# A change to a kernel

A Trainium2 kernel in raw Bass. Each change is traced through the code before it is run; then its result is given, and at the end why.

## The inputs

The reference program's inputs, by name, type and shape:

~~~text
x: float32 [4, 512, 288]
cond_1152: float32 [4, 288]
L0_cond_P: float32 [288, 64]
L0_cond_W: float32 [2016, 288]
L0_cond_b: float32 [2016]
L1_cond_W_qkv: float32 [288, 864]
L1_cond_b_qkv: float32 [864]
L1_cond_W_proj: float32 [288, 288]
L1_cond_b_proj: float32 [288]
L1_cond_W_fc1: float32 [288, 1152]
L1_cond_b_fc1: float32 [1152]
L1_cond_W_fc2: float32 [1152, 288]
L1_cond_b_fc2: float32 [288]
L1_cond_W_ada: float32 [288, 1728]
L1_cond_b_ada: float32 [1728]
L2_cond_w_qkv: float32 [288, 864]
L2_cond_b_qkv: float32 [864]
L2_cond_w_proj: float32 [288, 288]
L2_cond_b_proj: float32 [288]
L2_cond_qn_g: float32 [18]
L2_cond_qn_b: float32 [18]
L2_cond_kn_g: float32 [18]
L2_cond_kn_b: float32 [18]
L2_cond_w1: float32 [288, 1152]
L2_cond_b1: float32 [1152]
L2_cond_w2: float32 [1152, 288]
L2_cond_b2: float32 [288]
L2_cond_w_ada: float32 [288, 1728]
L2_cond_b_ada: float32 [1728]
L3_cond_w_adaln: float32 [288, 1728]
L3_cond_b_adaln: float32 [1728]
L3_cond_w_qkv: float32 [288, 864]
L3_cond_b_qkv: float32 [864]
L3_cond_w_proj: float32 [288, 288]
L3_cond_b_proj: float32 [288]
L3_cond_w_gate: float32 [288, 4]
L3_cond_w1: float32 [4, 288, 1152]
L3_cond_b1: float32 [4, 1152]
L3_cond_w2: float32 [4, 1152, 288]
L3_cond_b2: float32 [4, 288]
~~~

## The kernel

This version passes the check below. Parts that the changes do not touch are left out, as marked.

~~~python
from contextlib import ExitStack
import numpy as np
import concourse.bass as bass
from concourse import mybir
F32 = mybir.dt.float32
F32R = mybir.dt.float32r
ALU = mybir.AluOpType
ACT = mybir.ActivationFunctionType
AX = mybir.AxisListType.X
B, N, C = 4, 512, 288
H, HD = 16, 18
FF = 4 * C
D = 64
LAYERS = 3
EXPERTS = (1, 1, 4)
TT = N // 128
FT = FF // 128
NM = 3
MROWS = (126, 126, 36)
SCALE = float(HD) ** -0.5
LN_EPS, QK_EPS = 1e-6, 1e-5
VW = HD + 1
PAIRS = [(j, 7 + j) for j in range(7)] + [(14, 15)]
ORDER = [h for pair in PAIRS for h in pair]
NP = len(PAIRS)
PASSES = ((0, 0), (1, 1), (0, 2), (1, 3), (2, 0), (3, 1), (4, 4))
KROWS = (128, 128, 128, 128, 96)
QR0, QR1, QR2, QROW = 0, HD, 2 * HD, 3 * HD
HALF = 64
PLACED = 16 * 12
STEPS = 4 * B
SQUARINGS, DEGREE = 14, 6
ROUNDS = DEGREE - 1 + SQUARINGS
EBASE = [sum(EXPERTS[:l]) for l in range(LAYERS + 1)]
BANK = ("ln", "q", "k", "v", "qtok", "ktok", "max", "proj")
PLAIN = (
    [(2, "ln", 1, 2), (4, "q", 1, 0), (5, "q", 1, 1), (6, "q", 1, 2), (7, "k", 1, 0)],
    [(0, "k", 1, 1), (3, "k", 1, 2), (4, "proj", -1, 0), (6, "proj", -1, 1)],
    [(0, "proj", -1, 2), (2, "proj", -1, 3), (4, "v", 1, 0), (6, "v", 1, 1)] + [(4 + t, "stats", 2, t) for t in range(TT)],
    [(0, "v", 1, 2), (0, "mean", 2, 0), (2, "v", 1, 3), (2, "scale", 2, 0), (3, "scale", 2, 1), (4, "ln", 2, 0),
     (6, "ln", 2, 1)])
NORMED = (
# ... lines 43 to 50 left out
def query_unit(i):
    return i // 8, 1 - i % 2, i % 8 // 2
def key_unit(u):
    return u % 4 // 2, u % 2, u // 4
def plan(layer, s):
    b, g = divmod(s, 4)
    out = [(1, "max", s + 1, 0)] if s + 1 < STEPS else []
    if s > 0:
        out += [(u, "out", s - 1, k) for k, u in enumerate((1, 2, 2, 3))]
    if s == STEPS - 2:
        out += [(2 * t, "stats2", 0, t) for t in range(TT)]
    if s == STEPS - 1:
        out += [(0, "mean2", 0, 0), (4, "scale2", 0, 0), (5, "scale2", 0, 1)]
    out += [(u, kind, b + d, k) for u, kind, d, k in (NORMED if layer == 1 else PLAIN)[g] if 0 <= b + d < B]
    return sorted(out, key=lambda x: x[0])
def prologue(layer):
    def norm(b):
        return [("stats", b, t) for t in range(TT)] + [("mean", b, 0), ("scale", b, 0), ("scale", b, 1)]
    out = (norm(0) if layer == 0 else []) + [("split", 0, 0)] + [("ln", 0, c) for c in range(3)] + [("zero", 0, 0)]
    if layer == 1:
        out += [(qk + kind, 0, t) for qk in "qk" for t in range(TT) for kind in ("tok", "var")]
    else:
        out += norm(1)
    out += [(qk, 0, i) for qk in "qk" for i in range(NM)] + [("v", 0, t) for t in range(TT)]
    return out + (norm(1) if layer == 1 else [])
def warm_up(layer):
    out = [(17, "max", 0, 0)] + [(2 + 2 * c, "ln", 1, c) for c in range(3 if layer == 1 else 2)]
    if layer == 1:
        at = 9
        for kind, t in [("q", t) for t in range(TT)] + [("k", 0), ("k", 1)]:
            out.append((at, kind + "tok", 1, t))
            at += 3
            if (kind, t) != ("k", 1):
                out.append((at, kind + "var", 1, t))
    return sorted(out, key=lambda x: x[0])
EPILOGUE = [("out", STEPS - 1, k) for k in range(4)] + [("proj", B - 1, t) for t in range(TT)]
def all_order(layer):
    seq = prologue(layer) + [x[1:] for x in warm_up(layer)]
    for s in range(STEPS):
        seq += [x[1:] for x in plan(layer, s)]
    return seq + EPILOGUE
def misc_order(layer):
    return [key for key in all_order(layer) if key[0] in BANK]
def norm_plan(layer, b, f):
    if f == 1 and EXPERTS[layer] > 1:
        return [("gate", b, 0)]
    if f >= 6 and b + 1 < B:
        return [("ln", b + 1, f - 6)]
    return []
def norm_order(layer):
    seq = [("ln", 0, c) for c in range(3)]
    for b in range(B):
        for f_ in range(FT):
            seq += norm_plan(layer, b, f_)
    return seq
def number(orders):
    out, n = [], 0
    for seq in orders:
        out.append({key: n + i for i, key in enumerate(seq)})
        n += len(seq)
    return out
def build(nc, a, out):
    with ExitStack() as ctx:
        def sb(name, shape, dt=F32, where=ctx):
            return where.enter_context(nc.sbuf_tensor(name, shape, dt))
        ps = ctx.enter_context(nc.psum_tensor("ps", [128, 8, 512], F32))
        gate_rows = nc.dram_tensor("gate_rows", (LAYERS, B, 2, C), F32).ap()
        X = sb("X", [128, B * TT, C])
        ident = sb("ident", [128, 128])
        ada = sb("ada", [128, LAYERS, 3, 4, B])
        stats = sb("stats", [128, TT, 6])
        mv = sb("mv", [128, TT, 2])
        var4 = sb("var4", [128, TT])
        rowt0 = sb("rowt0", [128, TT])
        rstd = sb("rstd", [128, TT])
        neghalf = sb("neghalf", [128, H])
        xn = sb("xn", [128, TT, C + 64])
        act32 = sb("act32", [128, 2, N])
        gbc = sb("gbc", [128, B, C])
        rowt = sb("rowt", [128, TT, C])
        p0 = ExitStack()
        Psb = sb("Psb", [128, 3, D], F32, p0)
        PTz = sb("PT", [128, C], F32, p0)
        PT = PTz[0:D, :]
# ... lines 135 to 139 left out
        WA = sb("WA", [128, LAYERS, 3, 6 * C], F32, p0)
# ... lines 141 to 144 left out
        T = Tz[0:D, :]
        GIz = sb("GI", [128, 2 * D], F32, p0)
        GI = GIz[0:D, :]
        below = sb("below", [D, D], F32, p0)
        RG = sb("RG", [D, 2, D], F32, p0)
        NB = sb("NB", [D, D], F32, p0)
        small = sb("small", [D, 2, 8], F32, p0)
        plushalf = sb("plushalf", [D, 1], F32, p0)
        RT = sb("RT", [D, D], F32, p0)
# ... lines 154 to 156 left out
        BB, EF = BBz[0:D], EFz[0:D]
        ident2 = sb("ident2", [128, D], F32, p0)
        XT = sb("XT", [128, 3, N], F32, p0)
        YTz = sb("YT", [128, B, N], F32, p0)
        YT = YTz[0:D]
# ... lines 162 to 166 left out
        pa = ExitStack()
        Q3 = sb("Q3", [128, 2, NP, N], F32R, pa)
        K3 = sb("K3", [128, 2, NP, N], F32R, pa)
        stage = sb("stage", [126, 2, 2, NM, N], F32R, pa)
        Pr = sb("Pr", [128, 2, 4, N], F32, pa)
        V = sb("V", [128, 2, TT, 320], F32, pa)
        HQ = sb("HQ", [128, 5, N], F32R, pa)
        WQ = sb("WQ", [128, 5, 3 * C], F32R, pa)
        mrow, onerow = HQ[96:100, 4, :], WQ[96:97, 4, 0:N]
        WP = sb("WP", [128, 4, C], F32, pa)
# ... lines 177 to 180 left out
        squares = sb("squares", [128, C], F32, pa)
        qkcol = sb("qkcol", [126, 2, NM, 2], F32, pa)
        vrow = sb("vrow", [128, C], F32, pa)
        prow = sb("prow", [128, C], F32, pa)
        negmax = sb("negmax", [128, 2, TT, 4], F32, pa)
        QN = sb("QN", [128, TT, C], F32, pa)
# ... lines 187 to 191 left out
        HM = sb("HM", [128, B, 5, N], F32R, pm)
# ... lines 193 to 196 left out
        G = sb("G", [128, 3, 2, N], F32R, pm)
# ... lines 198 to 208 left out
        def sem(name):
            return ctx.enter_context(nc.semaphore(name))
# ... lines 211 to 260 left out
        a_free = sem("a_free")
        b_full = sem("b_full")
        b_free = sem("b_free")
        av_done = sem("av_done")
# ... lines 265 to 268 left out
        mrow_in = sem("mrow_in")
        staged = sem("staged")
        qk_var = sem("qk_var")
        qk_sum = sem("qk_sum")
# ... lines 273 to 278 left out
        wg_in = sem("wg_in")
        wg_split = sem("wg_split")
        f_full = sem("f_full")
        f_free = sem("f_free")
        g_ready = sem("g_ready")
        g_used = sem("g_used")
        acc_full = sem("acc_full")
        acc_free = sem("acc_free")
        norm_full = sem("norm_full")
        norm_free = sem("norm_free")
        hm_ready = sem("hm_ready")
        logits = sem("logits")
        cw_exp = sem("cw_exp")
        phase_over = sem("phase_over")
        out_done = sem("out_done")
        qk_in = [sem(f"qk_in{j}") for j in range(NP)]
        ones_set = sem("ones_set")
        ones_in = sem("ones_in")
        MISC = number([misc_order(l) for l in range(LAYERS)])
        NORM = number([norm_order(l) for l in range(LAYERS)])
        held = []
        for l in range(LAYERS):
            held += [(l, "att", *k) for k in misc_order(l) if k[0] in ("ln", "q", "k")]
            held += [(l, "mlp", *k) for k in norm_order(l) if k[0] == "ln"]
        HELD = {k: i for i, k in enumerate(held)}
        def shared(l, key):
            first = [k for k in prologue(l) if k[0] in BANK]
            return 6 if tuple(key) in first and first.index(tuple(key)) % 2 else 7
        steps = [0]
        def step():
            steps[0] += 1
            return steps[0]
        pool_steps = [0]
        def pool_step():
            pool_steps[0] += 1
            return pool_steps[0]
        def phase_begin(eng, k):
            eng.wait_ge(phase_over, 5 * k)
        def phase_end(eng):
            eng.sem_inc(phase_over, 1)
        def parts(dst, c):
            if c < 2:
                return dst[:, c, :], dst[:, 2 + c, :], slice(0, 128)
            return dst[0:96, 4, :], dst[32:64, 4, :], slice(32, 64)
        def low_of(eng, kind, i, k, h):
            if kind == "ln":
                hi, lo, rows = parts(HQ, k)
                high = hi if k < 2 else HQ[32:64, 4, :]
                return eng.tensor_tensor(lo, act32[rows, h % 2, :], high.bitcast(F32), ALU.subtract)
            rows, qk = MROWS[k], "qk".index(kind)
            return eng.tensor_tensor(stage[0:rows, qk, 1, k, :], act32[0:rows, h % 2, :],
                                     stage[0:rows, qk, 0, k, :].bitcast(F32), ALU.subtract)
        def two_banks(l, key):
            first = [k for k in prologue(l) if k[0] in BANK]
            return key in first[1:] and all(k[0] in ("ln", "q", "k") for k in (key, first[first.index(key) - 1]))
        def low_engine(l, kind, i):
            return "vector" if l == 1 or (kind == "ln" and i == 0) else "pool"
        def bc3(ap, n):
            return ap.unsqueeze(1).broadcast_to([ap.shape[0], n, ap.shape[1]])
        block = ctx.enter_context(nc.Block())
        @block.sync
        def _(sp):
# ... lines 341 to 359 left out
            phase_end(sp)
            def load3(dst, src, landed):
                sp.dma_start(dst[:, 0:2, :], src[0:256, :].rearrange("(s p) n -> p s n", p=128)).then_inc(landed, 16)
                for r in range(3):
                    sp.dma_start(dst[32 * r:32 * r + 32, 2, :], src[256:C, :]).then_inc(landed, 16)
            def wide(src):
                return src.broadcast_to([128, C])
            for l in range(LAYERS):
                phase_begin(sp, 2 * l + 1)
                load3(RawQ, a["w_qkv"][l], wq_in)
                sp.dma_start(WP[:, :, :], a["w_proj"][l]).then_inc(wp_in, 16)
                sp.dma_start(qkcol[:, :, :, :], a["qkcol"][l]).then_inc(wp_in, 16)
                sp.dma_start(vrow[:, :], wide(a["vrow"][l:l + 1])).then_inc(wp_in, 16)
                sp.dma_start(prow[:, :], wide(a["prow"][l:l + 1])).then_inc(wp_in, 16)
                for i in range(2):
                    sp.dma_start(qkrow[:, i, :], wide(a["qkrow"][l, i:i + 1])).then_inc(wp_in, 16)
                for b in range(B):
                    sp.dma_start(gbc[:, b, :], wide(gate_rows[l, b, 0:1, :])).then_inc(gate_in, 16)
                sp.wait_ge(ones_set, l + 1)
                for half in range(2):
                    row = HALF * half + QROW
                    sp.dma_start(
                        K3[row:row + 1, :, :, :].rearrange("p z h n -> p (z h) n").bitcast(F32),
                        onerow.bitcast(F32).unsqueeze(1).broadcast_to([1, 2 * NP, N])).then_inc(ones_in, 16)
                def place(b, p, which=(0, 1)):
                    if b > 1:
                        sp.wait_ge(b_full, 16 * (STEPS * l + 4 * (b - 2) + p // 2 + 1))
                    for qk in which:
                        dst = (Q3, K3)[qk]
                        for half, h in enumerate(PAIRS[p]):
                            m, j = divmod(h, 7)
                            for r, part in ((QR0, 0), (QR1, 1 - qk), (QR2, qk)):
                                at = HALF * half + r
                                sp.dma_start(
                                    dst[at:at + HD, b % 2, p, :].bitcast(F32),
                                    stage[HD * j:HD * j + HD, qk, part, m, :].bitcast(F32)).then_inc(qk_in[p], 16)
                def place_max(s):
                    sp.wait_ge(misc_free, MISC[l]["max", s, 0] + 1)
                    for i in range(4):
                        row = HALF * (i % 2) + QROW
                        sp.dma_start(
                            Q3[row:row + 1, s // 4 % 2, 2 * (s % 4) + i // 2, :].bitcast(F32),
                            HQ[96 + i:97 + i, 4, :].bitcast(F32)).then_inc(mrow_in, 16)
                sp.wait_ge(staged, 6 * 4 * l + 3)
                for p in range(2):
                    place(0, p, (0,))
                sp.wait_ge(staged, 6 * (4 * l + 1))
                for p in range(2):
                    place(0, p, (1,))
                for p in range(2, NP):
                    place(0, p)
                place_max(0)
                for s in range(STEPS):
                    b, g = divmod(s, 4)
                    if g == 0 and b > 0:
                        place(b, 6)
                        place(b, 7)
                    if s + 1 < STEPS:
                        place_max(s + 1)
                    if b + 1 < B:
                        if g == 1:
                            sp.wait_ge(staged, 6 * (4 * l + b + 2))
                            place(b + 1, 0)
                            place(b + 1, 1)
                        if g == 2:
                            place(b + 1, 2)
                            place(b + 1, 3)
                        if g == 3:
                            place(b + 1, 4)
                            place(b + 1, 5)
                phase_end(sp)
                phase_begin(sp, 2 * l + 2)
                E = EXPERTS[l]
                for e in range(E):
                    for q in range(6):
                        n = 6 * (EBASE[l] + e) + q
                        if n >= 3:
                            sp.wait_ge(w_split, 2 * (n - 2))
                        if q < 2:
                            sp.dma_start(raw[:, n % 3, :], a[f"w1_{l}"][e, 128 * q:128 * q + 128, :]).then_inc(w_raw[n % 3], 16)
                        elif q == 2:
                            for r in range(3):
                                sp.dma_start(raw[32 * r:32 * r + 32, n % 3, :], a[f"w1_{l}"][e, 256:C, :]).then_inc(w_raw[n % 3], 16)
                        else:
                            k = 3 * (q - 3)
# ... lines 445 to 460 left out
        def wg_in_total(l):
            n = 0
            for k in range(l + 1):
                n += 1 + EXPERTS[k] + B + (4 if EXPERTS[k] > 1 else 0)
            return 16 * n
        def raw_total(n):
            return 16 * ((2, 2, 4)[n % 3] * (n // 6) + (1, 1, 3, 2, 2, 4)[n % 6])
        @block.gpsimd
        def _(pool):
# ... lines 470 to 488 left out
            def norm_root(i):
                pool.wait_ge(var_ready, i + 1)
                pool.tensor_scalar(var4[:, :], mv[:, :, 1], LN_EPS, None, ALU.add).then_inc(pool_done, 1)
                pool.wait_ge(pool_done, pool_step())
                pool.tensor_tensor(rstd[:, :], var4[:, :], neghalf[:, 0:TT], ALU.pow).then_inc(rstd_ready, 1)
                pool.wait_ge(rstd_ready, i + 1)
            def heads_of(qk):
                return rowt[:, :, :] if qk else QN[:, :, :]
            def per_head(x):
                return x.unsqueeze(2).broadcast_to([128, x.shape[1], HD])
            def center(qk, b, t):
                n = 2 * TT * b + TT * qk + t
                x = heads_of(qk)[:, t, :]
                pool.wait_ge(qk_sum, n + 1)
                pool.tensor_scalar(qstat[:, 1, t, :], qstat[:, 0, t, :], 1.0 / HD, None, ALU.mult).then_inc(pool_done, 1)
                pool.wait_ge(pool_done, pool_step())
                xh = x.rearrange("p (h e) -> p h e", e=HD)
                pool.tensor_tensor(xh, xh, per_head(qstat[:, 1, t, :]), ALU.subtract).then_inc(pool_done, 1)
                pool.wait_ge(pool_done, pool_step())
                if n > 0:
                    pool.wait_ge(qk_var, n)
                pool.tensor_tensor(squares[:, :], x, x, ALU.mult).then_inc(qk_sq, 1)
            def head_roots(qk, b, t):
                n = 2 * TT * b + TT * qk + t
                v, r = qstat[:, 2, t, :], qstat[:, 3, t, :]
                pool.wait_ge(qk_var, n + 1)
                pool.tensor_scalar(v, v, 1.0 / HD, QK_EPS, ALU.mult, ALU.add).then_inc(pool_done, 1)
                pool.wait_ge(pool_done, pool_step())
                if b == 0:
# ... lines 518 to 520 left out
                pool.wait_ge(pool_done, pool_step())
                x = heads_of(qk)[:, t, :].rearrange("p (h e) -> p h e", e=HD)
                pool.tensor_tensor(x, x, per_head(r), ALU.mult).then_inc(qn_ready, 1)
                pool.wait_ge(qn_ready, n + 1)
            for l in range(LAYERS):
# ... lines 526 to 531 left out
                for kind, b, k in all_order(l):
# ... lines 533 to 536 left out
                    if kind in ("ln", "q", "k") and low_engine(l, kind, b) == "pool":
                        pool.wait_ge(misc_free, MISC[l][kind, b, k] + 1)
                        low_of(pool, kind, b, k, HELD[l, "att", kind, b, k]).then_inc(act_split if kind == "ln" else staged, 1)
                        if kind == "ln":
                            pool.wait_ge(act_split, 3 * (4 * l + b) + k + 1)
                        else:
                            pool.wait_ge(staged, 6 * (4 * l + b) + 3 * "qk".index(kind) + k + 1)
                    if kind in ("qtok", "ktok") and b > 0:
                        center("qk".index(kind[0]), b, k)
# ... lines 546 to 563 left out
        def _(dve):
# ... lines 565 to 583 left out
            def reduce_gram(j):
                k, r, m = j % 2, small[:, j % 2, 0:1], small[:, j % 2, 2:3]
                row = ps[0:D, k, 0:2 * D]
                dve.wait_ge(bc_g, j + 1)
                dve.reciprocal(r, row[:, j:j + 1]).then_inc(dve_done, 1)
                dve.wait_ge(dve_done, step())
                dve.scalar_tensor_tensor(out=m, in0=GI[:, j:j + 1], scalar=r, in1=below[:, j:j + 1],
                                         op0=ALU.mult, op1=ALU.mult).then_inc(dve_done, 1)
                dve.wait_ge(dve_done, step())
                dve.scalar_tensor_tensor(out=GI[:, :], in0=row, scalar=m, in1=GI[:, :],
                                         op0=ALU.mult, op1=ALU.add).then_inc(gi_upd, 1)
                dve.tensor_copy(RG[:, k, :], row[:, 0:D]).then_inc(n2_ready, 1)
# ... lines 596 to 619 left out
            def skew_add():
                dve.wait_ge(skew_mm, 1)
                dve.tensor_tensor(Up[:, :, :], ps[0:D, 6, 0:B * D].rearrange("p (b j) -> p b j", b=B),
                                  bc3(bsk[:, :], B), ALU.add).then_inc(up_ready, 1)
            def skew_scale():
                dve.wait_ge(skew_t, 1)
                dve.wait_ge(up_ready, 1)
                dve.scalar_tensor_tensor(out=Up[:, :, :], in0=ps[0:D, 7, 0:B * D].rearrange("p (b j) -> p b j", b=B),
                                         scalar=-1.0, in1=Up[:, :, :], op0=ALU.mult, op1=ALU.add).then_inc(dve_done, 1)
                dve.wait_ge(dve_done, step())
                sc = 2.0 ** -SQUARINGS
                for i, x in enumerate((sc, -sc)):
                    dve.tensor_scalar(BB[:, i, :, :], Up[:, :, :], x, None, ALU.mult).then_inc(skew_done, 1)
                    dve.tensor_scalar(EF[:, 0, i, :, :], Up[:, :, :], x / DEGREE, None, ALU.mult).then_inc(skew_done, 1)
# ... lines 634 to 678 left out
            def norm_stats(b, t):
                dve.bn_stats(stats[:, t, :], X[:, TT * b + t, :]).then_inc(dve_done, 1)
                step()
            def norm_mean():
                dve.wait_ge(dve_done, steps[0])
                for t in range(TT):
                    dve.bn_aggr(mv[:, t, :], stats[:, t, :]).then_inc(dve_done, 1)
                    step()
                dve.wait_ge(dve_done, steps[0])
                dve.tensor_copy(rowt0[:, 0:TT], mv[:, :, 0]).then_inc(var_ready, 1)
            def norm_scale(i, b, tiles):
                dve.wait_ge(rstd_ready, i + 1)
                for t in tiles:
                    dve.tensor_scalar(xn[:, t, 0:C], X[:, TT * b + t, :], mv[:, t, 0:1], rstd[:, t:t + 1],
                                      ALU.subtract, ALU.mult).then_inc(dve_done, 1)
                    step()
                dve.wait_ge(dve_done, steps[0])
                for r in range(2):
                    dve.tensor_copy(xn[:, tiles[0]:tiles[-1] + 1, C + 32 * r:C + 32 * r + 32],
                                    xn[:, tiles[0]:tiles[-1] + 1, C - 32:C]).then_inc(xn_ready, 1)
            def norm(i, b, free):
                for t in range(TT):
                    norm_stats(b, t)
                norm_mean()
                free()
                norm_scale(i, b, (0, 1))
                norm_scale(i, b, (2, 3))
            def split_weights(dst, src, c):
                if c < 2:
                    dve.tensor_copy(dst[:, c, :], src[:, :]).then_inc(dve_done, 1)
                    dve.wait_ge(dve_done, step())
                    return dve.tensor_tensor(dst[:, 2 + c, :], src[:, :], dst[:, c, :].bitcast(F32), ALU.subtract)
                dve.tensor_copy(dst[0:96, 4, :], src[0:96, :]).then_inc(dve_done, 1)
                dve.wait_ge(dve_done, step())
                return dve.tensor_tensor(dst[64:96, 4, :], src[64:96, :], dst[64:96, 4, :].bitcast(F32), ALU.subtract)
            for l in range(LAYERS):
                M, W = MISC[l], NORM[l]
                phase_begin(dve, 2 * l + 1)
                def heads_of(qk):
                    return rowt[:, :, :] if qk else QN[:, :, :]
                def work(kind, i, k):
# ... lines 720 to 732 left out
                    if kind == "out":
# ... lines 734 to 738 left out
                        elif k == 1:
                            dve.wait_ge(o_out, STEPS * l + i + 1)
                            dve.reciprocal(rsum[:, :], oTok[:, :, HD]).then_inc(o_rec, 1)
                        elif k == 2:
                            dve.wait_ge(o_rec, STEPS * l + i + 1)
# ... lines 744 to 751 left out
                    if kind in ("qvar", "kvar"):
# ... lines 753 to 756 left out
                        if i == 0:
                            dve.wait_ge(qk_sum, v + 1)
                            dve.tensor_scalar(qstat[:, 1, k, :], qstat[:, 0, k, :], 1.0 / HD, None, ALU.mult).then_inc(dve_done, 1)
                            dve.wait_ge(dve_done, step())
                            dve.tensor_tensor(x, x, qstat[:, 1, k, :].unsqueeze(2).broadcast_to([128, H, HD]),
# ... lines 762 to 798 left out
                    if kind in ("ln", "q", "k"):
                        if low_engine(l, kind, i) == "vector":
                            dve.wait_ge(misc_free, n + 1)
                            low_of(dve, kind, i, k, HELD[l, "att", kind, i, k]).then_inc(act_split if kind == "ln" else staged, 1)
                        return
                    dve.wait_ge(misc_full, n + 1)
                    bank = ps[:, shared(l, (kind, i, k)), :]
                    if kind == "v":
# ... lines 807 to 811 left out
                        dve.tensor_tensor(
                            V[:, i % 2, k, 0:H * VW].rearrange("p (h e) -> p h e", e=VW)[:, :, 0:HD],
                            bank[:, 0:C].rearrange("p (h e) -> p h e", e=HD),
                            vrow[:, :].rearrange("p (h e) -> p h e", e=HD), ALU.add).then_inc(misc_free, 1)
                    elif kind == "proj":
                        x = ptmp[:, :]
# ... lines 818 to 824 left out
                    elif kind in ("qtok", "ktok"):
                        qk = "qk".index(kind[0])
                        t = heads_of(qk)[:, k, :]
                        if k == 0 and i > 0:
                            dve.wait_ge(misc_full, M["qk"[qk], i - 1, NM - 1] + 1)
                        dve.tensor_tensor(t, bank[:, 0:C], qkrow[:, qk, :], ALU.add).then_inc(misc_free, 1)
                        dve.wait_ge(misc_free, n + 1)
                        dve.tensor_reduce(qstat[:, 0, k, :], t.rearrange("p (h e) -> p h e", e=HD),
                                          AX, ALU.add).then_inc(qk_sum, 1)
                def negmax_unit(s, i):
                    n = 16 * (STEPS * l + s) + i
                    if i == 0 and s >= 2:
                        dve.wait_ge(misc_full, M["max", s - 2, 0] + 1)
                    dve.wait_ge(a_full, n + 1)
                    pair, half, t = query_unit(i)
                    h = 2 * pair + half
                    dve.tensor_reduce(negmax[:, s % 2, t, h:h + 1], ps[:, 3 + n % 3, :],
                                      AX, ALU.max, negate=True).then_inc(a_free, 1)
# ... lines 843 to 862 left out
                E = EXPERTS[l]
                def mlp_norm(b):
                    def free():
                        dve.wait_ge(norm_full, W["ln", b - 1, 2] + 1)
                    norm(8 * l + 4 + b, b, free)
# ... lines 868 to 892 left out
                def split_hidden(n):
                    dve.wait_ge(f_free, n + 1)
                    if n >= 3:
                        U, ft = divmod(n - 3, FT)
                        if ft < FT - 1:
                            dve.wait_ge(g_used, (FT - 1) * U + ft + 1)
                        else:
                            dve.wait_ge(acc_full, TT * (U + 1))
                    x, k = g32[:, n % 2, :], n % 3
                    dve.tensor_copy(G[:, k, 0, :], x).then_inc(g_ready, 1)
                    dve.wait_ge(g_ready, 2 * n + 1)
                    dve.tensor_tensor(G[:, k, 1, :], x, G[:, k, 0, :].bitcast(F32), ALU.subtract).then_inc(g_ready, 1)
# ... lines 905 to 935 left out
                    def w(i, j):
                        p = pairs.index((i, j))
                        return wins[:, :, p:p + 1]
# ... lines 939 to 961 left out
                def weigh(b):
                    dve.wait_ge(cw_exp, b + 1)
                    dve.tensor_tensor(tmp4[:, 1, :, :], tmp4[:, 1, :, :], chosen[:, :, :], ALU.mult).then_inc(dve_done, 1)
                    dve.wait_ge(dve_done, step())
                    dve.tensor_reduce(top[:, 0, :], tmp4[:, 1, :, :], AX, ALU.add).then_inc(dve_done, 1)
                    dve.wait_ge(dve_done, step())
                    dve.reciprocal(top[:, 1, :], top[:, 0, :]).then_inc(dve_done, 1)
                    dve.wait_ge(dve_done, step())
                    dve.tensor_tensor(cw[:, b, :, :], tmp4[:, 1, :, :],
                                      top[:, 1, :].unsqueeze(2).broadcast_to([128, TT, 4]), ALU.mult).then_inc(dve_done, 1)
                    dve.wait_ge(dve_done, step())
# ... lines 973 to 981 left out
                for v, (e, b) in enumerate(units):
                    U = B * EBASE[l] + v
                    for ft in range(FT):
                        if e == 0:
# ... lines 986 to 990 left out
                            if E > 1 and ft == 3:
                                weigh(b)
                        if v == len(units) - 1 and ft == 5 and l + 1 < LAYERS:
                            norm(8 * (l + 1), 0, lambda: dve.wait_ge(norm_full, W["ln", B - 1, 2] + 1))
                        split_hidden(FT * U + ft)
                        if ft == 1 and v > 0:
                            finish(U - 1, *units[v - 1])
                        if e + 1 < E and b > 0 and ft in (3, 6):
                            piece(e + 1, 2 * (b - 1) + (ft == 6))
                finish(B * EBASE[l] + len(units) - 1, *units[-1])
                phase_end(dve)
        @block.scalar
        def _(act):
            act.wait_ge(p_in, 96)
            act.activation(cexp[:, :, :], ccol[:, :, :], ACT.Exp, scale=-1.0).then_inc(silu_exp, 1)
            def xt_copy(b, c):
                n = 3 * b + c
                rows = 128 if c < 2 else 32
                act.wait_ge(xt_mm, n + 1)
                if b > 0:
                    act.wait_ge(y_mm, b)
                act.activation(XT[0:rows, c, :], ps[0:rows, 4, :], ACT.Copy).then_inc(xt_ev, 1)
            def y_copy(b):
                act.wait_ge(y_mm, b + 1)
                act.activation(YT[:, b, :], ps[0:D, 5, :], ACT.Copy).then_inc(y_ev, 1)
            def exp_copy(r):
                act.wait_ge(exp_mm, 2 * r + 2)
                k = 1.0 / (DEGREE - 1 - r) if r < DEGREE - 1 else 1.0
                act.activation(EF[:, (r + 1) % 2].rearrange("p x b j -> p (x b j)"), ps[0:D, 6, :],
                               ACT.Copy, scale=k).then_inc(exp_ev, 1)
# ... lines 1021 to 1037 left out
            def hold(where, l, key):
                h = HELD[(l, where, *key)]
                if h >= 2:
                    pl, pw, *pk = held[h - 2]
                    if pw == "mlp":
                        act.wait_ge(hm_ready, 3 * (4 * pl + pk[1]) + pk[2] + 1)
                    elif pk[0] == "ln":
                        act.wait_ge(act_split, 3 * (4 * pl + pk[1]) + pk[2] + 1)
                    else:
                        act.wait_ge(staged, 6 * (4 * pl + pk[1]) + 3 * "qk".index(pk[0]) + pk[2] + 1)
                return act32[:, h % 2, :]
            for l in range(LAYERS):
                M, W = MISC[l], NORM[l]
                phase_begin(act, 2 * l + 1)
                def work(kind, i, k):
# ... lines 1053 to 1057 left out
                        act.activation(mrow, ps[0:4, 7, :], ACT.Copy).then_inc(misc_free, 1)
                    elif kind == "ln":
                        act.wait_ge(misc_full, n + 1)
                        rows = 128 if k < 2 else 96
                        if k == 0 and i > 0:
                            act.wait_ge(misc_full, M["v", i - 1, TT - 1] + 1)
                        shift, scale = ada[0:rows, l, k, 0, i:i + 1], ada[0:rows, l, k, 1, i:i + 1]
                        dst = hold("att", l, (kind, i, k))
                        act.activation(dst[0:rows, :], ps[0:rows, shared(l, (kind, i, k)), :], ACT.Identity, bias=shift, scale=scale)
                        act.activation(parts(HQ, k)[0], ps[0:rows, shared(l, (kind, i, k)), :], ACT.Identity,
                                       bias=shift, scale=scale).then_inc(misc_free, 1)
                    elif kind in ("q", "k"):
                        act.wait_ge(misc_full, n + 1)
                        rows, qk = MROWS[k], "qk".index(kind)
                        if kind == "q" and k == 0 and i > 0:
                            for placed in qk_in:
                                act.wait_ge(placed, PLACED * (4 * l + i))
                        if kind == "q" and k == 0 and i == 0:
                            act.wait_ge(wp_in, 96 * (l + 1))
                        dst = hold("att", l, (kind, i, k))
                        bias, scale = qkcol[0:rows, qk, k, 1:2], qkcol[0:rows, qk, k, 0:1] if l == 1 else 1.0
                        act.activation(dst[0:rows, :], ps[0:rows, shared(l, (kind, i, k)), :], ACT.Identity, bias=bias, scale=scale)
                        act.activation(stage[0:rows, qk, 0, k, :], ps[0:rows, shared(l, (kind, i, k)), :], ACT.Identity,
                                       bias=bias, scale=scale).then_inc(misc_free, 1)
                def exp_unit(s, u):
                    n, v = 16 * (STEPS * l + s) + u, 4 * (STEPS * l + s) + u // 4
                    if n == 16 * STEPS * l:
                        act.wait_ge(wq_split, 3 * (l + 1))
                    act.wait_ge(b_full, n + 1)
                    if u % 4 == 0 and v >= 2:
                        act.wait_ge(av_done, v - 1)
                    act.activation(Pr[:, (u // 4) % 2, u % 4, :], ps[:, n % 3, :], ACT.Exp, scale=SCALE).then_inc(b_free, 1)
# ... lines 1090 to 1101 left out
                E = EXPERTS[l]
                gelu = ACT.Gelu if l == 1 else ACT.Gelu_apprx_tanh
                def take_norm(b, c):
                    rows = 128 if c < 2 else 96
                    act.wait_ge(norm_full, W["ln", b, c] + 1)
                    dst = hold("mlp", l, ("ln", b, c))
                    shift, scale = ada[0:rows, l, c, 2, b:b + 1], ada[0:rows, l, c, 3, b:b + 1]
                    act.activation(dst[0:rows, :], ps[0:rows, 7, :], ACT.Identity, bias=shift, scale=scale)
                    act.activation(parts(HM[:, b], c)[0], ps[0:rows, 7, :], ACT.Identity,
                                   bias=shift, scale=scale).then_inc(norm_free, 1)
# ... lines 1112 to 1114 left out
                for v in range(E * B):
                    e, b = divmod(v, B)
                    for ft in range(FT):
                        n = FT * (B * EBASE[l] + v) + ft
# ... lines 1119 to 1132 left out
        def _(pe):
            mm = pe.matmul
            KD = (128, 128, 32)
# ... lines 1136 to 1141 left out
            def spread_gram(j):
                pe.wait_ge(gi_upd, j + 1)
                if j >= 2:
                    pe.wait_ge(n2_ready, j - 1)
                k = j % 2
                mm(ps[0:D, k, 0:2 * D], ident[:, j:j + 1].broadcast_to([128, D]), GIz[:, :],
                   start=True, stop=True).then_inc(bc_g, 1)
            def spread_top(j):
                if j > 0:
                    pe.wait_ge(t_upd, j)
                k = j % 2
                mm(ps[0:D, 2 + k, 0:D], ident[:, j:j + 1].broadcast_to([128, D]), Tz[:, :],
                   start=True, stop=True).then_inc(bc_t, 1)
            def x_transpose(b, c):
                n = 3 * b + c
                pe.wait_ge(x_in, 16 * B)
                if n > 0:
                    pe.wait_ge(xt_ev, n)
                for t in range(TT):
                    ins = pe.transpose(ps[0:KD[c], 4, 128 * t:128 * t + 128], X[:, TT * b + t, 128 * c:128 * c + KD[c]],
                                       ident[:, :])
                ins.then_inc(xt_mm, 1)
            def y_product(b):
                pe.wait_ge(xt_ev, 3 * b + 3)
                if b > 0:
                    pe.wait_ge(y_ev, b)
                for c in range(3):
                    ins = mm(ps[0:D, 5, :], Psb[0:KD[c], c, :], XT[0:KD[c], c, :], start=c == 0, stop=c == 2)
                ins.then_inc(y_mm, 1)
            def skew_columns(j0, j1):
                pe.wait_ge(w_in, 32)
                pe.wait_ge(silu_done, 1)
                pe.wait_ge(skew_zero, 1)
                o = ps[0:D, 6, 0:B * D].rearrange("p (b j) -> p b j", b=B)
                for j in range(j0, j1):
                    at = j * (j - 1) // 2
                    for c in range(3):
                        ins = mm(o[0:j, :, j], Wsk[0:KD[c], c, at:at + j], csil[0:KD[c], c, :], start=c == 0, stop=c == 2)
                if j1 == D:
                    ins.then_inc(skew_mm, 1)
            def skew_transpose():
                pe.wait_ge(up_ready, 1)
                for b in range(B):
                    ins = pe.transpose(ps[0:D, 7, D * b:D * b + D], Up[:, b, :], ident[0:D, 0:D])
                ins.then_inc(skew_t, 1)
# ... lines 1187 to 1261 left out
            def seven(o, lhs, rhs):
                for p in range(7):
                    w, h = PASSES[p]
                    ins = mm(o, lhs(w, h, KROWS[w]), rhs(w, h, KROWS[w]), start=p == 0, stop=p == 6)
                return ins
            for l in range(LAYERS):
                M, W = MISC[l], NORM[l]
                phase_begin(pe, 2 * l + 1)
                def work(kind, i, k):
# ... lines 1271 to 1279 left out
                    elif kind in ("q", "k") and l == 1:
# ... lines 1281 to 1283 left out
                        for t in range(TT):
                            ins = pe.transpose(bank[0:MROWS[k], 128 * t:128 * t + 128], src[:, t, 126 * k:126 * k + MROWS[k]],
                                               ident[:, :])
                    elif kind in ("q", "k"):
                        pe.wait_ge(act_split, 3 * (4 * l + i) + 3)
                        pe.wait_ge(wq_split, 3 * (l + 1))
                        at = C * "qk".index(kind) + 126 * k
                        ins = seven(bank[0:MROWS[k], :], lambda w, h, r: WQ[0:r, w, at:at + MROWS[k]],
                                    lambda w, h, r: HQ[0:r, h, :])
                    elif kind in ("v", "qtok", "ktok"):
# ... lines 1294 to 1298 left out
                    elif kind == "max":
                        pe.wait_ge(a_free, 16 * (STEPS * l + i + 1))
                        for t in range(TT):
                            ins = pe.transpose(bank[0:4, 128 * t:128 * t + 128], negmax[:, i % 2, t, :], ident[:, :])
                    elif kind == "proj":
                        pe.wait_ge(wp_in, 96 * (l + 1))
                        pe.wait_ge(ot_ready, STEPS * l + 4 * i + 4)
                        for g in range(4):
                            ins = mm(bank[:, 0:C], oT[:, (4 * i + g) % 5, 128 * k:128 * k + 128], WP[:, g, :],
                                     start=g == 0, stop=g == 3)
                    ins.then_inc(misc_full, 1)
                def query_scores(s, i):
                    n = 16 * (STEPS * l + s) + i
                    pair, half, t = query_unit(i)
                    p, z, at = 2 * (s % 4) + pair, s // 4 % 2, HALF * half
                    if i % 8 == 0:
                        pe.wait_ge(qk_in[p], PLACED * (4 * l + s // 4 + 1))
                    if n >= 3:
                        pe.wait_ge(a_free, n - 2)
                    mm(ps[:, 3 + n % 3, :], Q3[at:at + QROW, z, p, 128 * t:128 * t + 128], K3[at:at + QROW, z, p, :],
                       start=True, stop=True).then_inc(a_full, 1)
                def key_scores(s, u):
                    n = 16 * (STEPS * l + s) + u
                    if u == 0:
                        pe.wait_ge(mrow_in, 64 * (STEPS * l + s + 1))
                        if s == 0:
                            pe.wait_ge(ones_in, 32 * (l + 1))
                    if n >= 3:
                        pe.wait_ge(b_free, n - 2)
                    pair, half, t = key_unit(u)
                    p, z, at = 2 * (s % 4) + pair, s // 4 % 2, HALF * half
                    mm(ps[:, n % 3, :], K3[at:at + QROW + 1, z, p, 128 * t:128 * t + 128], Q3[at:at + QROW + 1, z, p, :],
                       start=True, stop=True).then_inc(b_full, 1)
                def values(s, t):
                    n = STEPS * l + s
                    pe.wait_ge(b_free, 16 * n + 4 * t + 4)
                    if t == 0:
                        pe.wait_ge(misc_free, M["v", s // 4, TT - 1] + 1)
                        if n > 0:
                            pe.wait_ge(o_out, n)
                    for i in range(4):
                        at = VW * (4 * (s % 4) + i)
                        ins = mm(ps[32 * i:32 * i + 32, 6, :], V[:, s // 4 % 2, t, at:at + 32], Pr[:, t % 2, i, :],
                                 start=t == 0, stop=t == TT - 1)
                    ins.then_inc(av_done, 1)
# ... lines 1344 to 1370 left out
                E = EXPERTS[l]
# ... lines 1372 to 1387 left out
                def hidden(e, b, ft):
                    n, k = FT * (B * (EBASE[l] + e) + b) + ft, (EBASE[l] + e) % 2
                    if ft == 0:
                        pe.wait_ge(hm_ready, 3 * (4 * l + b) + 3)
                        pe.wait_ge(w_split, 12 * (EBASE[l] + e) + 6)
                    if n >= 3:
                        pe.wait_ge(f_free, n - 2)
                    seven(ps[:, 4 + n % 3, :], lambda w, h, r: W1[0:r, k, w, 128 * ft:128 * ft + 128],
                          lambda w, h, r: HM[0:r, b, h, :]).then_inc(f_full, 1)
                def back(e, b, ft):
# ... lines 1398 to 1402 left out
                    for t in range(TT):
                        if ft == 0 and U > 0:
                            pe.wait_ge(acc_free, TT * (U - 1) + t + 1)
                        for p, (x, w) in enumerate(((0, 0), (1, 0), (0, 1))):
                            ins = mm(ps[:, t, 0:C], G[:, n % 3, x, 128 * t:128 * t + 128], W2[:, k, w, ft, :],
                                     start=ft == 0 and p == 0, stop=ft == FT - 1 and p == 2)
# ... lines 1409 to 1414 left out
                tiles = [(e, b, ft) for e in range(E) for b in range(B) for ft in range(FT)]
                for v, (e, b, ft) in enumerate(tiles):
                    if e == 0:
                        for key in norm_plan(l, b, ft):
# ... lines 1419 to 1425 left out
BACKGROUND = sorted(
# ... lines 1427 to 1431 left out
_INS = (["x", "P", "PT", "Wsk", "bsk", "cond", "ada_bcol", "ada_brow", "ada_w", "w_qkv", "w_proj", "qkcol", "vrow",
         "prow", "qkrow", "w_gate"] + [f"{n}_{l}" for l in range(LAYERS) for n in ("w1", "b1", "w2", "b2")])
def layout(inputs):
    g = {k: np.asarray(v) for k, v in inputs.items()}
    L = (dict(ada="L1_cond_W_ada", ba="L1_cond_b_ada", wq="L1_cond_W_qkv", bq="L1_cond_b_qkv", wp="L1_cond_W_proj",
# ... lines 1437 to 1462 left out
    for l in range(LAYERS):
# ... lines 1464 to 1479 left out
        for qk in range(2):
            for m in range(NM):
                r = MROWS[m]
                if l == 1:
                    o["qkcol"][l, :r, qk, m, 0] = np.tile(g["L2_cond_qn_g" if qk == 0 else "L2_cond_kn_g"], r // HD)
                    o["qkcol"][l, :r, qk, m, 1] = np.tile(g["L2_cond_qn_b" if qk == 0 else "L2_cond_kn_b"], r // HD)
# ... lines 1486 to 1488 left out
        E = EXPERTS[l]
# ... lines 1490 to 1495 left out
def kernel(**inputs):
    import concourse.bacc as bacc
    from concourse.bass_utils import run_bass_kernel_spmd
    nc = bacc.Bacc("TRN2", target_bir_lowering=False, num_devices=1)
    data = layout(inputs)
    arrays = {f"in_{k}": data[k] for k in _INS}
    aps = {k: nc.dram_tensor(f"in_{k}", data[k].shape, F32, kind="ExternalInput").ap() for k in _INS}
    result = nc.dram_tensor("out_0", (B, N, C), F32, kind="ExternalOutput").ap()
    build(nc, aps, result)
    r = run_bass_kernel_spmd(nc, [arrays], core_ids=[0])
    return r.results[0]["out_0"]
~~~

## The check

Each version is built for the chip and then run in the instruction-level simulator with its race detector on. The run must end, and the outputs must be finite and agree with the reference within bounds. A version can fail by a data race, a semaphore race, a deadlock, NaN or inf, wrong values, a read of memory that it has not written, or a refusal by the build. The simulator fills memory that was never written with NaN and refuses most reads of bytes that still belong to an earlier tile.

## Change 1, to the kernel above

~~~diff
--- before.py
+++ after.py
@@ -20,9 +20,8 @@
 SCALE = float(HD) ** -0.5
 LN_EPS, QK_EPS = 1e-6, 1e-5
 VW = HD + 1
-PAIRS = [(j, 7 + j) for j in range(7)] + [(14, 15)]
-ORDER = [h for pair in PAIRS for h in pair]
-NP = len(PAIRS)
+NP = H // 2
+ORDER = [h for p in range(NP) for h in (p, NP + p)]
 PASSES = ((0, 0), (1, 1), (0, 2), (1, 3), (2, 0), (3, 1), (4, 4))
 KROWS = (128, 128, 128, 128, 96)
 QR0, QR1, QR2, QROW = 0, HD, 2 * HD, 3 * HD
@@ -115,6 +114,7 @@
             return where.enter_context(nc.sbuf_tensor(name, shape, dt))
         ps = ctx.enter_context(nc.psum_tensor("ps", [128, 8, 512], F32))
         gate_rows = nc.dram_tensor("gate_rows", (LAYERS, B, 2, C), F32).ap()
+        heads_t = nc.dram_tensor("heads_t", (B, 2, 2, H, HD, N), F32).ap()
         X = sb("X", [128, B * TT, C])
         ident = sb("ident", [128, 128])
         ada = sb("ada", [128, LAYERS, 3, 4, B])
@@ -291,7 +291,8 @@
         cw_exp = sem("cw_exp")
         phase_over = sem("phase_over")
         out_done = sem("out_done")
-        qk_in = [sem(f"qk_in{j}") for j in range(NP)]
+        qk_in = [sem(f"qk_in{g}") for g in range(2)]
+        heads_out = [sem(f"heads_out{qk}") for qk in range(2)]
         ones_set = sem("ones_set")
         ones_in = sem("ones_in")
         MISC = number([misc_order(l) for l in range(LAYERS)])
@@ -381,18 +382,24 @@
                     sp.dma_start(
                         K3[row:row + 1, :, :, :].rearrange("p z h n -> p (z h) n").bitcast(F32),
                         onerow.bitcast(F32).unsqueeze(1).broadcast_to([1, 2 * NP, N])).then_inc(ones_in, 16)
-                def place(b, p, which=(0, 1)):
+                def spill(b, qk, m):
+                    sp.wait_ge(staged, 6 * (4 * l + b) + 3 * qk + m + 1)
+                    n = MROWS[m] // HD
+                    for part in range(2):
+                        sp.dma_start(heads_t[b, qk, part, 7 * m:7 * m + n].rearrange("h d n -> (h d) n"),
+                                     stage[0:MROWS[m], qk, part, m, :].bitcast(F32)).then_inc(heads_out[qk], 16)
+                def place(b, qk, g):
+                    sp.wait_ge(heads_out[qk], 16 * 6 * (4 * l + b + 1))
                     if b > 1:
-                        sp.wait_ge(b_full, 16 * (STEPS * l + 4 * (b - 2) + p // 2 + 1))
-                    for qk in which:
-                        dst = (Q3, K3)[qk]
-                        for half, h in enumerate(PAIRS[p]):
-                            m, j = divmod(h, 7)
-                            for r, part in ((QR0, 0), (QR1, 1 - qk), (QR2, qk)):
-                                at = HALF * half + r
-                                sp.dma_start(
-                                    dst[at:at + HD, b % 2, p, :].bitcast(F32),
-                                    stage[HD * j:HD * j + HD, qk, part, m, :].bitcast(F32)).then_inc(qk_in[p], 16)
+                        sp.wait_ge(b_full, 16 * (STEPS * l + 4 * (b - 2) + 2 * g + 2))
+                    dst = (Q3, K3)[qk]
+                    for half in range(2):
+                        h = NP * half + 4 * g
+                        for r, part in ((QR0, 0), (QR1, 1 - qk), (QR2, qk)):
+                            at = HALF * half + r
+                            sp.dma_start(
+                                dst[at:at + HD, b % 2, 4 * g:4 * g + 4, :].bitcast(F32),
+                                heads_t[b, qk, part, h:h + 4].rearrange("h d n -> d h n")).then_inc(qk_in[g], 16)
                 def place_max(s):
                     sp.wait_ge(misc_free, MISC[l]["max", s, 0] + 1)
                     for i in range(4):
@@ -400,33 +407,30 @@
                         sp.dma_start(
                             Q3[row:row + 1, s // 4 % 2, 2 * (s % 4) + i // 2, :].bitcast(F32),
                             HQ[96 + i:97 + i, 4, :].bitcast(F32)).then_inc(mrow_in, 16)
-                sp.wait_ge(staged, 6 * 4 * l + 3)
-                for p in range(2):
-                    place(0, p, (0,))
-                sp.wait_ge(staged, 6 * (4 * l + 1))
-                for p in range(2):
-                    place(0, p, (1,))
-                for p in range(2, NP):
-                    place(0, p)
+                for qk in range(2):
+                    for m in range(NM):
+                        spill(0, qk, m)
+                    if qk == 1:
+                        place(0, 0, 0)
+                place(0, 1, 0)
+                place(0, 0, 1)
+                place(0, 1, 1)
                 place_max(0)
                 for s in range(STEPS):
                     b, g = divmod(s, 4)
-                    if g == 0 and b > 0:
-                        place(b, 6)
-                        place(b, 7)
                     if s + 1 < STEPS:
                         place_max(s + 1)
                     if b + 1 < B:
                         if g == 1:
-                            sp.wait_ge(staged, 6 * (4 * l + b + 2))
-                            place(b + 1, 0)
-                            place(b + 1, 1)
+                            for qk in range(2):
+                                for m in range(NM):
+                                    spill(b + 1, qk, m)
                         if g == 2:
-                            place(b + 1, 2)
-                            place(b + 1, 3)
+                            place(b + 1, 0, 0)
+                            place(b + 1, 1, 0)
                         if g == 3:
-                            place(b + 1, 4)
-                            place(b + 1, 5)
+                            place(b + 1, 0, 1)
+                            place(b + 1, 1, 1)
                 phase_end(sp)
                 phase_begin(sp, 2 * l + 2)
                 E = EXPERTS[l]
@@ -1070,8 +1074,8 @@
                         act.wait_ge(misc_full, n + 1)
                         rows, qk = MROWS[k], "qk".index(kind)
                         if kind == "q" and k == 0 and i > 0:
-                            for placed in qk_in:
-                                act.wait_ge(placed, PLACED * (4 * l + i))
+                            for spilled in heads_out:
+                                act.wait_ge(spilled, 16 * 6 * (4 * l + i))
                         if kind == "q" and k == 0 and i == 0:
                             act.wait_ge(wp_in, 96 * (l + 1))
                         dst = hold("att", l, (kind, i, k))
@@ -1311,8 +1315,8 @@
                     n = 16 * (STEPS * l + s) + i
                     pair, half, t = query_unit(i)
                     p, z, at = 2 * (s % 4) + pair, s // 4 % 2, HALF * half
-                    if i % 8 == 0:
-                        pe.wait_ge(qk_in[p], PLACED * (4 * l + s // 4 + 1))
+                    if i == 0 and s % 2 == 0:
+                        pe.wait_ge(qk_in[s % 4 // 2], PLACED * (4 * l + s // 4 + 1))
                     if n >= 3:
                         pe.wait_ge(a_free, n - 2)
                     mm(ps[:, 3 + n % 3, :], Q3[at:at + QROW, z, p, 128 * t:128 * t + 128], K3[at:at + QROW, z, p, :],
~~~

### Trace

1. The hunks in order.
 - Constants: `PAIRS` goes. `NP = H // 2` = 8, and `ORDER` becomes (0,8),(1,9)...(7,15).
 - A new DRAM tensor `heads_t` (B,2,2,H,HD,N), with no layer index.
 - Semaphores: eight `qk_in` become two, and `heads_out[0..1]` are added.
 - `place(b,p,which)` becomes `spill(b,qk,m)` (stage to DRAM) and `place(b,qk,g)` (DRAM to four slots of Q3 or K3).
 - Sync's issue order: prologue spills and places; in the loop, spill at g==1, group 0 at g==2, group 1 at g==3; the g==0 places are removed.
 - Scalar's guard on overwriting `stage` waits on `heads_out`.
 - TensorE's `query_scores` waits on `qk_in[s % 4 // 2]` once per two steps.

2. Head mapping. `spill` m=0 writes heads 0..6 (126 rows, n=7), m=1 heads 7..13, m=2 heads 14..15 (36 rows, n=2). `place` puts head `NP*half + 4*g + j` into slot 4g+j. That gives slot p the heads p and 8+p, which is what `ORDER` lists. `layout` is partly left out, so its use of `ORDER` is not visible. No printed line still uses `PAIRS`.

3. Shapes. The destination `dst[at:at+18, z, 4g:4g+4, :]` is [18,4,512]. The source `[4,18,512]` rearranged to "d h n" is the same. Partitions come from dim 0 only. The last dimension is contiguous and the dtype is F32 on both sides through `bitcast`. Rows 0..17, 18..35 and 36..53 stay below row 54, which `place_max` and the ones row use. The spill's source starts at partition 0. These DMAs go out from SP without cast or accumulate, so HWDGE may carry them.

4. Counts. A spill of one qk is 3 m x 2 parts x 16 = 96, which equals `16 * 6`. A group gets 2 qk x 2 halves x 3 parts x 16 = 192 = `PLACED`. For l=0, b=0 the waits are 96 and 192; for l=2, b=3 they are 96*12 and 192*12. Both agree.

5. Does DRAM read-after-write hold? The Trainium skill's DMA page says the same queue does not order a DMA that reads an earlier DMA's output; only the full completion count does. `sp.wait_ge(heads_out[qk], 16 * 6 * (4 * l + b + 1))` is that full count, and spill(b+1) is not issued before every place of b has passed it. Partial increments of a later batch therefore cannot fill it.

6. Does layer l+1 overwrite `heads_t[b]` while layer l reads it? TensorE waits for each group's 192 before its queries, for every b, and then ends its phase. Sync enters the next attention phase through `phase_begin`, so the reads are over.

7. Is `stage` overwritten early? Scalar, at q, k=0, i=1, waits for both `heads_out` at 96*(4l+1), so all twelve reads of batch 0 have landed. Low halves are written after scalar's `misc_free`. The removed `qk_in` wait protected only these reads of `stage`.

8. Q3/K3 reuse. For b=2, g=0 the wait is `b_full` >= 16*(16l+2), so key steps 0 and 1 are complete, and the queries of those steps precede them on TensorE. For g=1 it is 16*(16l+4), covering steps 2 and 3. Batches 0 and 1 go to slots that are fresh after the phase barrier.

9. Prologue. Six spills wait for `staged` counts 1..6 (plus 24l), with q before k as printed. Groups 0 and 1 are issued before `place_max(0)`. Queries of steps 0 and 1 need group 0, and steps 2 and 3 need group 1; neither depends on a max. The start does not block.

10. Now the loop, where placement moved later. At which sync iteration does batch 1's group 0 go out? s=1: `place_max(2)`, then six spills. s=2: `place_max(3)` first, then `place(1,0,0)` and `place(1,1,0)`. `place_max(3)` begins with `sp.wait_ge(misc_free, MISC[l]["max", s, 0] + 1)` for key ("max",3,0). So query step 4 cannot start until TensorE has issued max 3 and scalar has copied it. Before the change, slots 0 and 1 went out at s=1, needing max 2 but not max 3.

11. When does TensorE need group 0 of batch 1? The interleaving loop is left out, but `plan` prints `(1, "max", s + 1, 0)`: max s+1 is issued at unit 1 of main step s. It waits `a_free` >= 16*(STEPS*l+s+2), so all sixteen queries of step s+1 are issued by about unit 1 of step s. The queries of step s+2 then likely run during main step s. The warm-up agrees: `(17, "max", 0, 0)` is unit 16+1, the unit 1 of a virtual step -1, which gives 32 warm-up units for query steps 0 and 1.

12. Main step 2, TensorE's order. Query n=64 (step 4, i=0) belongs to unit 0, and ("max",3,0) belongs to unit 1. At i==0 and s%2==0, `query_scores(4,0)` does `pe.wait_ge(qk_in[0], 192*(4l+2))`. The value at that point is 192*(4l+1). The missing 192 come from `place(1,*,0)`, which sync holds behind `place_max(3)`. That needs TensorE's max 3, standing behind the query on the in-order TensorE stream. The cycle closes: TensorE to sync's DMA, to scalar's `misc_free`, to TensorE's max.

13. Could the hidden loop avoid it? Only if query 64 came after unit 1's work in step 2, while query 63 had already gone before max 3. That needs the lead to be about 30 or 31 units rather than 32. The printed lines allow this but do not suggest it. The old order fits 32 exactly: `k` block 2 is produced at step 1 unit 3, slots 0 and 1 are placed in sync's s=1 iteration, and queries of step 4 begin with step 2.

14. Group 1. Query step 6 would run in main step 4. `place(1,*,1)` follows `place_max(4)`, whose max sits in main step 3. This has a full step of margin, so only group 0 is late.

15. Other waits by sync: spill at s=1 waits `staged` up to 6*(4l+2), the same total and iteration as before. In `PLAIN` this is reached at unit 3 of step 1, and no query waits on it before step 2. `NORMED` is left out.

16. Weighing: data order, counts and mapping hold on the printed lines. The one fault is the placement of group 0 one sync iteration late, behind a max that TensorE issues after the query needing the group. If the lead is 32 units it bites on every schedule, in the first layer at main step 2. The remaining doubt is the unseen interleaving loop. The forecast is a deadlock.

Verdict before the run: it deadlocks (chance of passing: 24 in 100).

### Result

The version deadlocked.

~~~text
DeadlockException: Deadlock detected!
simulate(): machine quiescent with 10 timeline(s) still parked — deadlock:
  Core 0: PE waits for SP, SP waits for ACT, ACT waits for PE.
  Core 0: PE is stuck at I-13717 (EventSemaphore, just before kernel.py:1322): qk_in0 (Sem187) is 192 and must be >= 384. SP I-183 (DMACopy, kernel.py:400) would add 16, but comes 4 instructions after I-178, where SP is stuck; 131 more instructions would add to it.
  Core 0: SP is stuck at I-178 (DMACopy, kernel.py:407): misc_free (Sem149) is 25 and must be >= 26. ACT I-9047 (Activation, kernel.py:1062) would add 1, but comes 2 instructions after I-9044, where ACT is stuck; 258 more instructions would add to it.
  Core 0: ACT is stuck at I-9044 (Activation, kernel.py:1093): b_full (Sem153) is 33 and must be >= 34. PE I-13720 (Matmult, kernel.py:1334) would add 1, but comes 2 instructions after I-13717, where PE is stuck; 734 more instructions would add to it.
  Core 0: PL is stuck at I-1280 (TensorScalarPtr, kernel.py:495): var_ready (Sem145) is 2 and must be >= 3. DVE I-3819 (TensorCopy, kernel.py:692) would add 1, but comes 32 instructions after I-3763, where DVE is stuck; 21 more instructions would add to it.
~~~

## Trying a fix

Step 12 found it: PE's `qk_in0` 192 of 384 is query step 4, SP's `misc_free` 25 of 26 `place_max(3)`, ACT's `b_full` 33 of 34 step 2's unit 1. Group 0 must be issued before `place_max(3)`; directly after the spills restores the old iteration.

~~~diff
--- before.py
+++ after.py
@@ -426,5 +426,4 @@
                                 for m in range(NM):
                                     spill(b + 1, qk, m)
-                        if g == 2:
                             place(b + 1, 0, 0)
                             place(b + 1, 1, 0)
~~~

Both group 0 places now follow the six spills under `g == 1`, so they need the `staged` total that the old code awaited there, the spills' landing, and for later batches a `b_full` count of steps already past. None needs max 3. Group 1 keeps its full step of margin. `place_max(4 * b + 2)` still orders new `qk_in` increments after the previous batch's waits. The remaining risk is a race or a wrong head order in left-out lines, hidden by the early stop. Chance of passing: 88 in 100.

The patched version passed the check.

The passing run confirms that the cycle is gone and that no second fault stops the check; the patched version was not run on a chip. The patch cures the fault: query step 4 no longer depends on max 3. Every spill and wide copy stays. It gives up the sync iteration between spills and group 0, so sync now waits for the spills to land before it reaches `place_max(3)`.

## Why change 1 failed

Each queue stops at its own wait, so a copy inherits every wait in front of it. This comes from the code, and the message bears it out. Before the change, slots 0 and 1 of batch 1 went out under `g == 1`, behind `place_max(2)` and the `staged` wait but ahead of `place_max(3)`; that order kept the cycle from closing. A chip running these waits would hang as well (not run).

The trace in hindsight. The forecast of a deadlock was right, and step 12 decided it. Steps 11 to 13 rested on the left-out interleaving loop and inferred a lead of 32 units. The message settles the part that matters: query 64 falls between key scores 32 and 33. It also shows the scalar engine stopped at exponential unit 33, in front of its max copy, a link that the trace did not name. The passing run of the patched version settles the doubts in steps 2 and 15 about `layout` and `NORMED` as far as the simulator checks them. No second fault showed.

To carry over. When copies on an in-order queue are regrouped or moved behind other waits, list the waits now in front of them and check that none needs, directly or through another engine, work that the consuming engine issues after its own wait on those copies.
